# A change to a kernel

A Trainium2 kernel in raw Bass. Each change is traced through the code before it is run; then its result is given, and at the end why.

## The inputs

From the reference program:

~~~python
kernel_name = 'mk_adaln_d1_jaxref_r8_5775f3'
_drawn_inputs = setup_inputs
def setup_inputs(seed: int=0):
    np.random.seed(seed)
    _w = jnp.asarray
    def _L0_attn_setup():
        import jax, jax.numpy as jnp
        import numpy as np
        DT = 1.0
        N_HEAD = 16
        key = jax.random.key(seed)
        ks = jax.random.split(key, 10)
        B, T, D = (2, 256, 128)
        s = 1.0 / np.sqrt(D)
        return {'x': jax.random.normal(ks[0], (B, T, D), dtype=jnp.float32), 'Wq': jax.random.uniform(ks[1], (D, D), jnp.float32, -s, s), 'bq': jnp.zeros((D,), jnp.float32), 'Wk': jax.random.uniform(ks[2], (D, D), jnp.float32, -s, s), 'bk': jnp.zeros((D,), jnp.float32), 'Wv': jax.random.uniform(ks[3], (D, D), jnp.float32, -s, s), 'bv': jnp.zeros((D,), jnp.float32), 'Wo': jax.random.uniform(ks[4], (D, D), jnp.float32, -s, s), 'bo': jnp.zeros((D,), jnp.float32), 'alpha': jnp.float32(0.01)}
    _L0_attn_in = _L0_attn_setup()
    def _L0_ffn_setup():
        import jax, jax.numpy as jnp
        import numpy as np
        B, S, D = (2, 256, 128)
        E, K, F = (16, 2, 64)
        FS = 128
        key = jax.random.key(seed)
        ks = jax.random.split(key, 8)
        def w(k, shape, fan_in):
            return jax.random.normal(k, shape, jnp.float32) / np.sqrt(fan_in).astype(np.float32)
        return {'x': jax.random.normal(ks[0], (B, S, D), jnp.float32), 'Wr': w(ks[1], (D, E), D), 'Wg': w(ks[2], (E, D, F), D), 'Wu': w(ks[3], (E, D, F), D), 'Wd': w(ks[4], (E, F, D), F), 'Sg': w(ks[5], (D, FS), D), 'Su': w(ks[6], (D, FS), D), 'Sd': w(ks[7], (FS, D), FS)}
    _L0_ffn_in = _L0_ffn_setup()
    _L0_c = _w((lambda *s: np.random.randn(*s).astype(np.float32) * 0.05)(8, 128))
    _L0_wmod = _w((lambda *s: np.random.randn(*s).astype(np.float32) * 0.05)(128, 6 * 128) * 128 ** (-0.5))
    _d = {'L0_attn_x': _L0_attn_in['x'], 'L0_attn_Wq': _L0_attn_in['Wq'], 'L0_attn_bq': _L0_attn_in['bq'], 'L0_attn_Wk': _L0_attn_in['Wk'], 'L0_attn_bk': _L0_attn_in['bk'], 'L0_attn_Wv': _L0_attn_in['Wv'], 'L0_attn_bv': _L0_attn_in['bv'], 'L0_attn_Wo': _L0_attn_in['Wo'], 'L0_attn_bo': _L0_attn_in['bo'], 'L0_attn_alpha': _L0_attn_in['alpha'], 'L0_ffn_Wr': _L0_ffn_in['Wr'], 'L0_ffn_Wg': _L0_ffn_in['Wg'], 'L0_ffn_Wu': _L0_ffn_in['Wu'], 'L0_ffn_Wd': _L0_ffn_in['Wd'], 'L0_ffn_Sg': _L0_ffn_in['Sg'], 'L0_ffn_Su': _L0_ffn_in['Su'], 'L0_ffn_Sd': _L0_ffn_in['Sd'], 'L0_c': _L0_c, 'L0_wmod': _L0_wmod}
    _x0 = _d['L0_attn_x']
    _d['L0_attn_x'] = jax.random.normal(jax.random.fold_in(jax.random.key(seed), 1), (8, 256, 128), dtype=_x0.dtype)
    del _x0
    return _d
def setup_inputs(seed=0):
    import zlib
    import numpy as np
    out = dict(_drawn_inputs(seed))
    spreads = {'L0_attn_bq': (0.0, 0.8),
     'L0_attn_bk': (0.0, 0.8),
     'L0_attn_bv': (0.0, 0.564),
     'L0_attn_bo': (0.0, 0.313)}
    factors = {'L0_attn_Wq': 8.0,
     'L0_attn_Wk': 8.0,
     'L0_attn_Wv': 8.0,
     'L0_attn_Wo': 3.802,
     'L0_ffn_Wr': 3.323,
     'L0_ffn_Wg': 3.324,
     'L0_ffn_Wu': 3.144,
     'L0_ffn_Wd': 3.139}
    for name, (base, spread) in spreads.items():
        noise = np.random.default_rng([zlib.crc32(name.encode()), seed]).standard_normal(out[name].shape)
        drawn = base * np.exp(spread * noise) if base else spread * noise
        out[name] = jnp.asarray(drawn.astype(out[name].dtype))
    for name, factor in factors.items():
        out[name] = (out[name] * factor).astype(out[name].dtype)
    return out
~~~

## The kernel

This version passes the check below. Parts that the changes do not touch are left out, as marked.

~~~python
from contextlib import ExitStack
import numpy as np
import concourse.bass as bass
from concourse import mybir
F32 = mybir.dt.float32
F32R = mybir.dt.float32r
BF16 = mybir.dt.bfloat16
ALU = mybir.AluOpType
ACT = mybir.ActivationFunctionType
AX_X = mybir.AxisListType.X
P = 128
NB, SEQ, D = 8, 256, 128
HEADS, HD = 16, 8
E, FE, FS = 16, 64, 128
EPS = 1e-5
CHUNK = 512
NCHUNK = NB * SEQ // CHUNK
TT = CHUNK // P
BPC = CHUNK // SEQ
QUAD = 4
NG = HEADS // QUAD
STEPS = BPC * HEADS
QUADS = STEPS // QUAD
SLOTS = 4
VW, VD = 32, 9
NU = E * FE // P + FS // P
ROUTED = NU - 1
STACK = SLOTS * 16
PAIR = QUAD // 2
RING = 2 * QUAD
SB = QUAD
FR = 3
GU = 4
LAG_D = 3
NEG = -3.0e38
HUGE = 3.0e38
Q_HI, Q_LO, K_LO, K_HI = range(4)
SLOT_BLOCKS = ((Q_HI, K_HI), (Q_HI, K_LO), (Q_LO, K_HI), (Q_LO, K_LO))
SPLITS = ((), (), (0,), (1, 2), (3,), (4, 5), (6,), (7, 8))
W_Q, W_K, W_V, W_O = range(4)
B_Q, B_K, B_V, B_O = range(4)
SA, CA1, SB_, CB1, GA, GB = range(6)
def build(nc, x, c_t, w_attn, vecs, alpha, w_r, w_gu, w_d, w_mod, lag, ident, out):
    x_v = x.rearrange("(n p) d -> p n d", p=P)
    out_v = out.rearrange("(n p) d -> p n d", p=P)
    cw_dram = nc.dram_tensor("cw_dram", [NCHUNK, E, CHUNK], F32)
    with ExitStack() as ctx:
        def sb(name, shape, dt=F32):
            return ctx.enter_context(nc.sbuf_tensor(name, shape, dt))
        def sem(name):
            return ctx.enter_context(nc.semaphore(name))
# ... lines 52 to 54 left out
        wa_sb = sb("wa_sb", [P, 4, D])
        vec_sb = sb("vec_sb", [P, 4])
        wr_sb = sb("wr_sb", [P, E])
        wgu_sb = sb("wgu_sb", [P, NU, 2, P])
        wgu_hi = sb("wgu_hi", [P, NU, 2, P], F32R)
        wgu_lo = sb("wgu_lo", [P, NU, 2, P], F32R)
        wd_sb = sb("wd_sb", [P, NU, D])
        wd_hi = sb("wd_hi", [P, NU, D], F32R)
        wd_lo = sb("wd_lo", [P, NU, D], F32R)
        wmod_sb = sb("wmod_sb", [P, 6, D])
        ct_sb, silu_c = sb("ct_sb", [P, NB]), sb("silu_c", [P, NB])
        mod_t = sb("mod_t", [P, 6, NB])
        gate_s, gate_m = sb("gate_s", [P, 2, NB]), sb("gate_m", [P, 2, NB])
        bo2, ga_bo = sb("bo2", [P, 1]), sb("ga_bo", [P, NB])
        nhalf = sb("nhalf", [P, TT])
        x_all = sb("x_all", [P, NCHUNK * TT, D])
        stats, mv, var_e, rstd = (sb("stats", [P, TT, 6]), sb("mv", [P, TT, 2]),
                                  sb("var_e", [P, TT]), sb("rstd", [P, TT]))
        stats2, mv2, var_e2, rstd2 = (sb("stats2", [P, TT, 6]), sb("mv2", [P, TT, 2]),
                                      sb("var_e2", [P, TT]), sb("rstd2", [P, TT]))
        xn, xn2 = sb("xn", [P, TT, D]), sb("xn2", [P, TT, D])
        nmean, nmr = sb("nmean", [P, TT]), sb("nmr", [P, TT])
        nmean2, nmr2 = sb("nmean2", [P, TT]), sb("nmr2", [P, TT])
# ... lines 78 to 80 left out
        qk = sb("qk", [P, 4, CHUNK], F32R)
        qk_st = sb("qk_st", [P, 2, NG, CHUNK], F32R)
# ... lines 83 to 102 left out
        bank = [ctx.enter_context(nc.psum_tensor(f"bank{i}", [P, CHUNK], F32)) for i in range(8)]
        ps_s, ps_t, ps_o, ps_m = bank[0:SB], bank[SB:SB + 2], bank[6], bank[7]
        ps_gu, ps_y, ps_x = bank[0:GU], bank[GU:GU + 2], bank[6]
        s = {n: sem(n) for n in (
            "ld_x0 ld_x ld_mod ld_attn ld_decay ld_ffn nalpha_ok decay_raw decay_ok silu_ok modt_mm modt_ok "
            "bo_mm bo_ok gate_a gate_b gate_c gate_ok gabo_ok vone_ok pool_init lg_init whi_ok wlo_ok "
            "stats_ok mv_ok vare_ok rstd_ok nmean_ok nmr_ok xn_ok lnt_done h_ok qk_mm qk_hi_ok qk_lo_ok v_mm v_ok "
            "s_done ttr_done nd_done t_done exp_done pv_done ot_ok c_done rs_ok norm_ok "
# ... lines 111 to 115 left out
        s_st = [sem(f"stacked{g}") for g in range(NG)]
        s_cwb = [sem(f"cwb_in{u}") for u in range(ROUTED)]
        s_out = sem("out_written")
        block = ctx.enter_context(nc.Block())
        def of_chunk(ap, c):
            return ap[:, c, :]
        def xs_of(c):
            return x_all[:, c * TT:c * TT + TT, :]
        def seq_cols(b):
            return slice(b * SEQ, b * SEQ + SEQ)
        @block.sync
        def _(sp):
            sp.dma_start(x_all[:, 0:TT, :], x_v[:, 0:TT, :]).then_inc(s["ld_x0"], 16)
            for ap, dram in ((ct_sb[:], c_t), (wmod_sb[:], w_mod)):
                sp.dma_start(ap, dram).then_inc(s["ld_mod"], 16)
            for ap, dram in ((id_f[:], ident), (wa_sb[:], w_attn), (vec_sb[:], vecs)):
                sp.dma_start(ap, dram).then_inc(s["ld_attn"], 16)
            for ap, dram in ((decay[:], lag), (alpha_sb[:], alpha.to_broadcast([P, 1]))):
                sp.dma_start(ap, dram).then_inc(s["ld_decay"], 16)
            sp.dma_start(x_all[:, TT:, :], x_v[:, TT:, :]).then_inc(s["ld_x"], 16)
            for ap, dram in ((wr_sb[:], w_r), (wgu_sb[:], w_gu), (wd_sb[:], w_d)):
                sp.dma_start(ap, dram).then_inc(s["ld_ffn"], 16)
            def stack(c, g):
                if g == 0 or c == 0:
                    sp.wait_ge(s["qk_lo_ok"], c * 2 + 2)
                if c:
                    sp.wait_ge(s["s_done"], (c - 1) * STEPS + 8 * g + 8)
                for slot, (bq, bk) in enumerate(SLOT_BLOCKS):
                    sp.dma_start(qk_st[slot:P:SLOTS, :, g, :].bitcast(F32),
                                 qk[32 * g:32 * g + 32, bq:bk + 1:bk - bq, :].bitcast(F32)).then_inc(s_st[g], 16)
            def weights_out(c):
                sp.wait_ge(s["cwt_ok"], c + 1)
                sp.dma_start(cw_dram[c], cw_t[:]).then_inc(s["cw_out"], 16)
            def weights_in(c, u):
                if c:
                    sp.wait_ge(s["mul_done"], (c - 1) * ROUTED + u + 1)
                for k in range(2):
                    e = 2 * u + k
                    sp.dma_start(cwb[k * FE:k * FE + FE, u, :],
                                 cw_dram[c, e:e + 1, :].to_broadcast([FE, CHUNK])).then_inc(s_cwb[u], 16)
            for c in range(NCHUNK):
                for g in range(NG):
                    stack(c, g)
            weights_out(0)
            sp.wait_ge(s["cw_out"], 16)
            for u in range(ROUTED):
                weights_in(0, u)
            weights_out(1)
            for c in range(NCHUNK):
                for u in range(ROUTED):
                    if c + 1 < NCHUNK:
                        if u == 0:
                            sp.wait_ge(s["cw_out"], 16 * (c + 2))
                        weights_in(c + 1, u)
                    if u == 5 and c:
                        sp.wait_ge(s["y_added"], c)
                        sp.dma_start(out_v[:, (c - 1) * TT:c * TT, :], xs_of(c - 1)).then_inc(s_out, 16)
                if c + 2 < NCHUNK:
                    weights_out(c + 2)
            c = NCHUNK - 1
            sp.wait_ge(s["y_added"], c + 1)
            sp.dma_start(out_v[:, c * TT:c * TT + TT, :], xs_of(c)).then_inc(s_out, 16)
            sp.wait_ge(s_out, 16 * NCHUNK)
        @block.gpsimd
        def _(pool):
            nc.gpsimd.memset(nhalf[:], -0.5).then_inc(s["pool_init"], 1)
            nc.gpsimd.memset(lg[:], NEG).then_inc(s["lg_init"], 1)
            def rstd_of(c, mv_, var_, rstd_, ready, mid, done):
                pool.wait_ge(s[ready], c + 1)
                nc.gpsimd.tensor_scalar(var_[:], mv_[:, :, 1], 1.0, EPS, ALU.mult, ALU.add).then_inc(s[mid], 1)
                pool.wait_ge(s[mid], c + 1)
                nc.gpsimd.tensor_tensor(rstd_[:], var_[:], nhalf[:], ALU.pow).then_inc(s[done], 1)
            def shift_of(c, mv_, nmean_, rstd_, nmr_, ready, mid, done):
                nc.gpsimd.tensor_scalar(nmean_[:], mv_[:, :, 0], -1.0, None, ALU.mult).then_inc(s[mid], 1)
                pool.wait_ge(s[ready], c + 1)
                pool.wait_ge(s[mid], c + 1)
                nc.gpsimd.tensor_tensor(nmr_[:], nmean_[:], rstd_[:], ALU.mult).then_inc(s[done], 1)
            def ln1(c):
                rstd_of(c, mv, var_e, rstd, "mv_ok", "vare_ok", "rstd_ok")
                shift_of(c, mv, nmean, rstd, nmr, "rstd_ok", "nmean_ok", "nmr_ok")
            def ln2(c):
                rstd_of(c, mv2, var_e2, rstd2, "mv2_ok", "vare2_ok", "rstd2_ok")
                shift_of(c, mv2, nmean2, rstd2, nmr2, "rstd2_ok", "nmean2_ok", "nmr2_ok")
            def negdiff(i, q):
                for n in range(QUAD * q, QUAD * q + QUAD):
                    pool.wait_ge(s["ttr_done"], i * STEPS + n + 1)
                    for t in range(BPC):
                        last = nc.gpsimd.tensor_scalar(sc[:, n % RING, t, :], sc[:, n % RING, t, :], -1.0,
                                                       mx[:, n % RING, t:t + 1], ALU.mult, ALU.add)
                    last.then_inc(s["nd_done"], 1)
            def chunk(i):
                for q in range(QUADS):
                    negdiff(i, q)
                    if q == 0 and i < NCHUNK - 1:
                        ln1(i + 1)
                    if q == (4 if i == NCHUNK - 1 else 6) and i:
                        ln2(i - 1)
            pool.wait_ge(s["pool_init"], 1)
            ln1(0)
            nc.gpsimd.memset(v_one[:], 0.0).then_inc(s["pool_init"], 1)
            pool.wait_ge(s["pool_init"], 2)
            for k in range(2):
                cells = v_one[:, k, 0:TT * HEADS * VW].rearrange("p (a w) -> p a w", w=VW)
                nc.gpsimd.memset(cells[:, :, VD + HD:VD + HD + 1], 1.0).then_inc(s["vone_ok"], 1)
            for i in range(NCHUNK):
                chunk(i)
            for i in range(NCHUNK):
                for u in range(NU):
                    pool.wait_ge(s["ahi_ok"], i * NU + u + 1)
                    nc.gpsimd.tensor_tensor(act_lo[:, u % FR, :], act[:, u % FR, :],
                                            act_hi[:, u % FR, :].bitcast(F32), ALU.subtract).then_inc(s["alo_ok"], 1)
                    if i == 0 and u == 6:
                        ln2(NCHUNK - 1)
        @block.scalar
        def _(act_e):
            def affine(dst, src, at, scale, bias):
                return nc.scalar.activation(dst, src, ACT.Identity, bias=bias[:, at:at + 1],
                                            scale=scale[:, at:at + 1])
            def h1(c):
                act_e.wait_ge(s["lnt_done"], c + 1)
                for b in range(BPC):
                    last = affine(h_t[:, seq_cols(b)], ps_m[:, seq_cols(b)], c * BPC + b,
                                  mod_t[:, CA1, :], mod_t[:, SA, :])
                last.then_inc(s["h_ok"], 1)
            def xn_of(c, rstd_, nmr_, dst, ready, done, tiles=range(TT)):
                act_e.wait_ge(s[ready], c + 1)
                for t in tiles:
                    last = nc.scalar.activation(dst[:, t, :], x_all[:, c * TT + t, :], ACT.Identity,
                                                bias=nmr_[:, t:t + 1], scale=rstd_[:, t:t + 1])
                if tiles[-1] == TT - 1:
                    last.then_inc(s[done], 1)
            def qk_hi_of(c, i, ps):
                act_e.wait_ge(s["qk_mm"], c * 2 + i + 1)
                if c and i == 0:
                    act_e.wait_ge(s_st[NG - 1], c * STACK)
                nc.scalar.activation(qk[:, (Q_HI, K_HI)[i], :], ps[:], ACT.Identity,
                                     bias=vec_sb[:, (B_Q, B_K)[i]:(B_Q, B_K)[i] + 1],
                                     scale=1.0).then_inc(s["qk_hi_ok"], 1)
            def v_take(c, ps):
                act_e.wait_ge(s["v_mm"], c + 1)
                if c > 1:
                    act_e.wait_ge(s["pv_done"], (c - 1) * QUADS)
                cells = v_one[:, c % 2, 0:TT * HEADS * VW].rearrange("p (a w) -> p a w", w=VW)
                nc.scalar.activation(cells[:, :, VD:VD + HD], ps[:].rearrange("p (a d) -> p a d", d=HD),
                                     ACT.Copy).then_inc(s["v_ok"], 1)
# ... lines 261 to 275 left out
            def gated(c):
                act_e.wait_ge(s["wo_done"], c + 1)
                for b in range(BPC):
                    last = affine(res_t[:, seq_cols(b)], ps_m[:, seq_cols(b)], c * BPC + b, mod_t[:, GA, :], ga_bo)
                last.then_inc(s["rt_ok"], 1)
            def h2(c, parts=(0, 1)):
                act_e.wait_ge(s["ln2t_done"], c + 1)
                for k in parts:
                    dst, done = ((h2_t[:], "h2t_ok"), (of_chunk(h2_hi, c), "h2hi_ok"))[k]
                    for b in range(BPC):
                        last = affine(dst[:, seq_cols(b)], ps_m[:, seq_cols(b)], c * BPC + b,
                                      mod_t[:, CB1, :], mod_t[:, SB_, :])
                    last.then_inc(s[done], 1)
            def router_exp(c):
                act_e.wait_ge(s["ls_ok"], c + 1)
                nc.scalar.activation(ex[:], ex[:], ACT.Exp).then_inc(s["ex_ok"], 1)
            def weights_take(c):
                act_e.wait_ge(s["cwt_done"], c + 1)
                if c:
                    act_e.wait_ge(s["cw_out"], 16 * c)
                nc.scalar.activation(cw_t[:], ps_m[0:E, :], ACT.Copy).then_inc(s["cwt_ok"], 1)
            def split(k):
                if k == 0:
                    act_e.wait_ge(s["ld_ffn"], 48)
                nc.scalar.activation(wgu_hi[:, k, :, :], wgu_sb[:, k, :, :], ACT.Copy)
                nc.scalar.activation(wd_hi[:, k, :], wd_sb[:, k, :], ACT.Copy).then_inc(s["whi_ok"], 1)
# ... lines 302 to 307 left out
            def late(i, q):
                prev, nxt = i > 0, i < NCHUNK - 1
                if q == 0 and i > 1:
                    h2(i - 2)
                if q == 1 and prev:
                    out_t(i - 1, 1)
                if q == 2 and nxt:
                    h1(i + 1)
                if q == 3 and nxt:
                    qk_hi_of(i + 1, 0, ps_m)
                if q == 2 and not nxt:
                    attn_take(i - 1)
                if q == 6 and not nxt:
                    h2(i - 1)
                if q == 4 and prev and nxt:
                    gated(i - 1)
                if q == 5:
                    out_t(i, 0)
                if q == 6 and nxt:
                    v_take(i + 1, ps_m)
                if q == (7 if nxt else 5) and i > 1:
                    weights_take(i - 2)
            def chunk(i):
                prev, nxt = i > 0, i < NCHUNK - 1
                for q in range(QUADS):
                    early(i, q)
                    if q:
                        exps(i, q - 1, 0)
                    elif prev:
                        exps(i - 1, QUADS - 1, 0)
                    late(i, q)
                    if q:
                        exps(i, q - 1, 1)
                    elif prev:
                        exps(i - 1, QUADS - 1, 1)
                    if q == (7 if nxt else 5) and prev:
                        xn_of(i - 1, rstd2, nmr2, xn2, "nmr2_ok", "xn2_ok")
                    if q == 1 and nxt:
                        xn_of(i + 1, rstd, nmr, xn, "nmr_ok", "xn_ok")
                    if q == 3 and i > 1:
                        router_exp(i - 2)
                    if not prev:
                        for k in SPLITS[q]:
                            split(k)
            act_e.wait_ge(s["ld_mod"], 32)
            nc.scalar.activation(silu_c[:], ct_sb[:], ACT.Silu).then_inc(s["silu_ok"], 1)
            act_e.wait_ge(s["ld_decay"], 32)
            act_e.wait_ge(s["nalpha_ok"], 1)
            nc.scalar.activation(decay[:], decay[:], ACT.Exp, scale=nalpha[:, 0:1]).then_inc(s["decay_raw"], 1)
            act_e.wait_ge(s["modt_ok"], 2)
            h1(0)
            qk_hi_of(0, 0, ps_m)
            qk_hi_of(0, 1, ps_t[0])
            act_e.wait_ge(s["vone_ok"], 2)
            v_take(0, ps_t[1])
            act_e.wait_ge(s["gabo_ok"], 1)
            for i in range(NCHUNK):
                chunk(i)
# ... lines 366 to 368 left out
            def upper(i, u):
                act_e.wait_ge(s["act_ok"], i * NU + u + 1)
                if i or u >= FR:
                    act_e.wait_ge(s["down_done"], i * NU + u + 1 - FR)
                nc.scalar.activation(act_hi[:, u % FR, :], act[:, u % FR, :], ACT.Copy).then_inc(s["ahi_ok"], 1)
            def y_gated(c):
                act_e.wait_ge(s["down_done"], c * NU + NU)
                for b in range(BPC):
                    at = c * BPC + b
                    last = nc.scalar.activation(y_t[:, seq_cols(b)], ps_y[c % 2][:, seq_cols(b)], ACT.Identity,
                                                scale=mod_t[:, GB, at:at + 1])
                last.then_inc(s["yt_ok"], 1)
            c = NCHUNK - 1
            for i in range(NCHUNK):
                for u in range(NU):
# ... lines 384 to 386 left out
                    if u < ROUTED:
                        nc.scalar.activation(gate[:], gate[:], ACT.Silu).then_inc(s["silu_done"], 1)
                    else:
                        if n > 1:
                            act_e.wait_ge(s["act_ok"], n - 1)
                        nc.scalar.activation(gate_u[:, n % 2, :], gate[:], ACT.Silu).then_inc(s["silu_done"], 1)
                    if u:
                        upper(i, u - 1)
# ... lines 395 to 398 left out
                    if i == 0:
# ... lines 400 to 404 left out
                            gated(c)
                        if u == 5:
                            weights_take(c - 1)
                        if u >= 7:
                            xn_of(c, rstd2, nmr2, xn2, "nmr2_ok", "xn2_ok", ((0, 1), (2, 3))[u - 7])
                    if i == 1:
                        if u in (1, 2):
                            h2(c, (u - 1,))
                        if u == 8:
                            router_exp(c)
                    if i == 2 and u == 2:
                        weights_take(c)
            upper(c, NU - 1)
            y_gated(c)
        @block.vector
        def _(dve):
            def ln_stats(c, st, sem_st):
                for t in range(TT):
                    last = nc.vector.bn_stats(st[:, t, :], x_all[:, c * TT + t, :])
                last.then_inc(s[sem_st], 1)
            def ln_mean(c, st, mv_, sem_st, sem_mv):
                dve.wait_ge(s[sem_st], c + 1)
                for t in range(TT):
                    last = nc.vector.bn_aggr(mv_[:, t, :], st[:, t, :])
                last.then_inc(s[sem_mv], 1)
            def ln_apply0():
                dve.wait_ge(s["rstd_ok"], 1)
                for t in range(TT):
                    last = nc.vector.tensor_scalar(xn[:, t, :], x_all[:, t, :], mv[:, t, 0:1], rstd[:, t:t + 1],
                                                   ALU.subtract, ALU.mult)
                last.then_inc(s["xn_ok"], 1)
            def qk_lo_of(c, i, ps):
                dve.wait_ge(s["qk_hi_ok"], c * 2 + i + 1)
                bias = vec_sb[:, (B_Q, B_K)[i]:(B_Q, B_K)[i] + 1]
                nc.vector.scalar_tensor_tensor(qk[:, (Q_LO, K_LO)[i], :], ps[:], bias,
                                               qk[:, (Q_HI, K_HI)[i], :].bitcast(F32), ALU.add,
                                               ALU.subtract).then_inc(s["qk_lo_ok"], 1)
# ... lines 442 to 457 left out
            def h2_lo_of(c):
                dve.wait_ge(s["h2hi_ok"], c + 1)
                nc.vector.tensor_tensor(of_chunk(h2_lo, c), h2_t[:], of_chunk(h2_hi, c).bitcast(F32),
                                        ALU.subtract).then_inc(s["h2lo_ok"], 1)
# ... lines 462 to 497 left out
            def head(i, n):
                dve.wait_ge(s["s_done"], i * STEPS + n + 1)
                if i or n >= RING:
                    dve.wait_ge(s["t_done"], i * STEPS + n - RING + 1)
                for t in range(BPC):
                    last = nc.vector.tensor_tensor_reduce(
                        sc[:, n % RING, t, :], ps_s[n % SB][:, t * SEQ:t * SEQ + SEQ], decay[:, t, :],
                        1.0, NEG, ALU.mult, ALU.max, mx[:, n % RING, t:t + 1])
                last.then_inc(s["ttr_done"], 1)
            def route_a(c):
                r_take(c)
                r_top(c)
            def route_b(c):
                r_shift(c)
                r_fill(c)
                r_strike(c)
            def route_c(c):
                r_sum(c)
                r_inverse(c)
                r_keep(c)
                r_weight(c)
            def split(k):
                dve.wait_ge(s["whi_ok"], k + 1)
                nc.vector.tensor_tensor(wgu_lo[:, k, :, :], wgu_sb[:, k, :, :],
                                        wgu_hi[:, k, :, :].bitcast(F32), ALU.subtract)
                nc.vector.tensor_tensor(wd_lo[:, k, :], wd_sb[:, k, :], wd_hi[:, k, :].bitcast(F32),
                                        ALU.subtract).then_inc(s["wlo_ok"], 1)
# ... lines 525 to 533 left out
            def late(i, q):
                prev, nxt = i > 0, i < NCHUNK - 1
                if q == 0 and nxt:
                    if not prev:
                        dve.wait_ge(s["ld_x"], 16)
                    ln_stats(i + 1, stats, "stats_ok")
                    ln_mean(i + 1, stats, mv, "stats_ok", "mv_ok")
                if q == 5 and nxt:
                    qk_lo_of(i + 1, 1, ps_m)
                if q == (6 if nxt else 4) and prev:
                    ln_stats(i - 1, stats2, "stats2_ok")
                    ln_mean(i - 1, stats2, mv2, "stats2_ok", "mv2_ok")
                if q == 7 and not nxt:
                    h2_lo_of(i - 1)
                    route_a(i - 1)
                    route_b(i - 1)
                if i > 1:
                    if q == 1:
                        route_a(i - 2)
                        h2_lo_of(i - 2)
                    if q == 2:
                        route_b(i - 2)
                    if q == (4 if nxt else 3):
                        route_c(i - 2)
            def chunk(i):
                for q in range(QUADS):
                    head(i, QUAD * q)
                    early(i, q)
                    for n in range(QUAD * q + 1, QUAD * q + QUAD):
                        head(i, n)
                    late(i, q)
                    if i == 0:
                        for k in SPLITS[q]:
                            split(k)
            dve.wait_ge(s["ld_x0"], 16)
            ln_stats(0, stats, "stats_ok")
            ln_mean(0, stats, mv, "stats_ok", "mv_ok")
            dve.wait_ge(s["ld_decay"], 32)
            nc.vector.tensor_scalar(nalpha[:], alpha_sb[:], -1.0, None, ALU.mult).then_inc(s["nalpha_ok"], 1)
            dve.wait_ge(s["modt_mm"], 1)
            nc.vector.tensor_copy(mod_t[:, SA:SB_ + 1:SB_ - SA, :],
                                  ps_s[0][:, 0:2 * NB].rearrange("p (m b) -> p m b", m=2)).then_inc(s["modt_ok"], 1)
            nc.vector.tensor_scalar(mod_t[:, CA1:CB1 + 1:CB1 - CA1, :],
                                    ps_s[0][:, 2 * NB:4 * NB].rearrange("p (m b) -> p m b", m=2),
                                    1.0, None, ALU.add).then_inc(s["modt_ok"], 1)
            ln_apply0()
            gate = mod_t[:, GA:GB + 1, :]
            nc.vector.tensor_copy(gate, ps_s[0][:, 4 * NB:6 * NB].rearrange("p (m b) -> p m b", m=2)).then_inc(s["gate_a"], 1)
            dve.wait_ge(s["gate_a"], 1)
            nc.vector.tensor_scalar(gate_s[:], gate, 0.0, 2.0, ALU.is_ge, ALU.mult).then_inc(s["gate_b"], 1)
            dve.wait_ge(s["gate_b"], 1)
            nc.vector.tensor_scalar(gate_s[:], gate_s[:], -1.0, None, ALU.add).then_inc(s["gate_b"], 1)
            dve.wait_ge(s["gate_b"], 2)
            nc.vector.tensor_tensor(gate_m[:], gate, gate_s[:], ALU.mult).then_inc(s["gate_c"], 1)
            dve.wait_ge(s["gate_c"], 1)
            nc.vector.scalar_tensor_tensor(gate, gate_m[:], 0.25, gate_s[:], ALU.max, ALU.mult).then_inc(s["gate_ok"], 1)
            dve.wait_ge(s["decay_raw"], 1)
            nc.vector.tensor_scalar(decay[:], decay[:], float(HD) ** -0.5, None, ALU.mult).then_inc(s["decay_ok"], 1)
            qk_lo_of(0, 0, ps_m)
            qk_lo_of(0, 1, ps_t[0])
            dve.wait_ge(s["bo_mm"], 1)
            nc.vector.tensor_tensor(bo2[:], ps_s[1][:, 0:1], vec_sb[:, B_O:B_O + 1], ALU.add).then_inc(s["bo_ok"], 1)
            dve.wait_ge(s["bo_ok"], 1)
            dve.wait_ge(s["gate_ok"], 1)
            nc.vector.tensor_scalar(ga_bo[:], mod_t[:, GA, :], bo2[:, 0:1], None, ALU.mult).then_inc(s["gabo_ok"], 1)
            dve.wait_ge(s["lg_init"], 1)
            dve.wait_ge(s["decay_ok"], 1)
            for i in range(NCHUNK):
                chunk(i)
            def y_add(c):
                dve.wait_ge(s["yx_done"], c + 1)
                nc.vector.tensor_tensor(xs_of(c), xs_of(c), ps_x[:].rearrange("p (t d) -> p t d", t=TT),
                                        ALU.add).then_inc(s["y_added"], 1)
            c = NCHUNK - 1
            for i in range(NCHUNK):
                for u in range(NU):
# ... lines 610 to 620 left out
                    nc.vector.tensor_tensor(act[:, r, :], gate_u[:, n % 2, :], (gate if u < ROUTED else up)[:],
                                            ALU.mult).then_inc(s["act_ok"], 1)
                    if i and u == 5:
                        y_add(i - 1)
# ... lines 625 to 632 left out
                            ln_stats(c, stats2, "stats2_ok")
                            ln_mean(c, stats2, mv2, "stats2_ok", "mv2_ok")
                    if i == 1:
                        if u == 3:
                            h2_lo_of(c)
                        if u == 5:
                            route_a(c)
                        if u == 6:
                            route_b(c)
                    if i == 2 and u == 0:
                        route_c(c)
            y_add(c)
        @block.tensor
        def _(pe):
            def mm(o, l, r, start=True, stop=True, check=True, transpose=False):
                return nc.tensor.matmul(o, l, r, start=start, stop=stop, skip_group_check=not check,
                                        is_transpose=transpose or None)
            def transpose4(dst, src):
                for t in range(TT):
                    last = mm(dst[:, t * P:t * P + P], src[:, t, :], id_f[:], transpose=True)
                return last
            def tiles(ap):
                return ap[:].rearrange("p (t k) -> p t k", t=TT)
            def lnt(c):
                pe.wait_ge(s["xn_ok"], c + 1)
                transpose4(ps_m, xn).then_inc(s["lnt_done"], 1)
            def project(c, i, ps):
                pe.wait_ge(s["h_ok"], c + 1)
                mm(ps[:], wa_sb[:, (W_Q, W_K)[i], :], h_t[:]).then_inc(s["qk_mm"], 1)
            def project_v(c, ps):
                pe.wait_ge(s["h_ok"], c + 1)
                for t in range(TT):
                    last = mm(ps[:, t * P:t * P + P], h_t[:, t * P:t * P + P], wa_sb[:, W_V, :])
                last.then_inc(s["v_mm"], 1)
# ... lines 667 to 679 left out
            def turn(i, q, half):
                for n in range(QUAD * q + PAIR * half, QUAD * q + PAIR * half + PAIR):
                    pe.wait_ge(s["nd_done"], i * STEPS + n + 1)
                    if i or n >= 2:
                        pe.wait_ge(s["exp_done"], i * STEPS + n - 1)
                    for kt in range(BPC):
                        for qt in range(BPC):
                            at = kt * SEQ + qt * P
                            last = mm(ps_t[n % 2][:, at:at + P], sc[:, n % RING, qt, kt * P:kt * P + P], id_f[:],
                                      transpose=True)
                    last.then_inc(s["t_done"], 1)
# ... lines 691 to 716 left out
            def ln2t(c):
                pe.wait_ge(s["xn2_ok"], c + 1)
                transpose4(ps_m, xn2).then_inc(s["ln2t_done"], 1)
            def router(c):
                pe.wait_ge(s["h2t_ok"], c + 1)
                pe.wait_ge(s["h2hi_ok"], c + 1)
                for t in range(TT):
                    last = mm(ps_m[:, t * E:t * E + E], h2_t[:, t * P:t * P + P], wr_sb[:])
                last.then_inc(s["r_done"], 1)
            def weights_turn(c):
                pe.wait_ge(s["cw_ok"], c + 1)
                for t in range(TT):
                    last = mm(ps_m[0:E, t * P:t * P + P], cw[:, t, :], id_f[:], transpose=True)
                last.then_inc(s["cwt_done"], 1)
# ... lines 731 to 760 left out
            def late(i, q):
                nxt = i < NCHUNK - 1
                if q == 0 and i > 1:
                    if i > 2:
                        pe.wait_ge(s["cwt_ok"], i - 2)
                    else:
                        pe.wait_ge(s["norm_ok"], 2 * i - 1)
                    ln2t(i - 2)
                if q == 1 and i > 1:
                    router(i - 2)
                if q == 2 and nxt:
                    if i:
                        pe.wait_ge(s["norm_ok"], 2 * i)
                    else:
                        pe.wait_ge(s["qk_lo_ok"], 2)
                    lnt(i + 1)
                if q == 3 and nxt:
                    if i:
                        pe.wait_ge(s["at_ok"], i)
                    project(i + 1, 0, ps_m)
                if not nxt:
                    if q == 2:
                        attn_turn(i - 1)
                    if q == 3:
                        res_turn(i - 1)
                    if q == 5:
                        pe.wait_ge(s["x2_ok"], i)
                        weights_turn(i - 2)
                    if q == 6:
                        pe.wait_ge(s["norm_ok"], 2 * i + 1)
                        ln2t(i - 1)
                    if q == 7:
                        router(i - 1)
                if q == 4 and i and nxt:
                    pe.wait_ge(s["qk_lo_ok"], 2 * i + 3)
                    project_o(i - 1)
                if q == 6 and nxt:
                    if i:
                        pe.wait_ge(s["x2_ok"], i)
                    else:
                        pe.wait_ge(s["qk_lo_ok"], 4)
                    project_v(i + 1, ps_m)
                if q == 7 and i > 1 and nxt:
                    pe.wait_ge(s["norm_ok"], 2 * i + 1)
                    weights_turn(i - 2)
            def chunk(i):
                for q in range(QUADS):
                    scores(i, q)
                    early(i, q)
                    if q:
                        turn(i, q - 1, 0)
                    elif i:
                        turn(i - 1, QUADS - 1, 0)
                    if q > 1:
                        values(i, q - 2)
                    elif i:
                        values(i - 1, QUADS - 2 + q)
                    late(i, q)
                    if q:
                        turn(i, q - 1, 1)
                    elif i:
                        turn(i - 1, QUADS - 1, 1)
            pe.wait_ge(s["ld_mod"], 32)
            pe.wait_ge(s["silu_ok"], 1)
            for k, m in enumerate((0, 3, 1, 4, 2, 5)):
                last = mm(ps_s[0][:, k * NB:k * NB + NB], wmod_sb[:, m, :], silu_c[:])
            last.then_inc(s["modt_mm"], 1)
            pe.wait_ge(s["ld_attn"], 48)
            mm(ps_s[1][:, 0:1], wa_sb[:, W_O, :], vec_sb[:, B_V:B_V + 1]).then_inc(s["bo_mm"], 1)
            lnt(0)
            project(0, 0, ps_m)
            project(0, 1, ps_t[0])
            project_v(0, ps_t[1])
            pe.wait_ge(s["gabo_ok"], 1)
            pe.wait_ge(s["v_ok"], 1)
            for i in range(NCHUNK):
                chunk(i)
# ... lines 838 to 840 left out
            pe.wait_ge(s["wlo_ok"], NU)
            def part(i, u, half, done):
                dst, hi, lo = ps_gu[(2 * (i * NU + u) + half) % GU], of_chunk(h2_hi, i), of_chunk(h2_lo, i)
                mm(dst[:], wgu_hi[:, u, half, :], hi, stop=False)
                mm(dst[:], wgu_lo[:, u, half, :], hi, start=False, stop=False)
                mm(dst[:], wgu_hi[:, u, half, :], lo, start=False).then_inc(s[done], 1)
            def down(i, u):
                pe.wait_ge(s["alo_ok"], i * NU + u + 1)
# ... lines 849 to 860 left out
            for i in range(NCHUNK):
                if i:
                    pe.wait_ge(s["h2lo_ok"], i + 1)
                for u in range(NU):
# ... lines 865 to 888 left out
                            pe.wait_ge(s["x2_ok"], c + 1)
                            weights_turn(c - 1)
                    if i == 1:
                        if u == 1:
                            pe.wait_ge(s["cwt_ok"], c)
                            ln2t(c)
                        if u == 4:
                            router(c)
                    if i == 2 and u == 2:
                        pe.wait_ge(s["lg_ok"], c + 1)
                        weights_turn(c)
            for u in range(NU - LAG_D, NU):
                down(c, u)
            y_turn(c)
_OUT = ("out_0_dram", (NB * SEQ, D))
def kernel(**inputs):
# ... lines 905 to 911 left out
    w_gu = np.stack([by_unit(a["Wg"], a["Sg"]), by_unit(a["Wu"], a["Su"])], axis=2)
    w_d = np.concatenate([a["Wd"].reshape(E // 2, P, D), a["Sd"].reshape(1, P, D)]).transpose(1, 0, 2)
    def by_slot(w):
        return w.reshape(NG, QUAD, HD, *w.shape[1:]).swapaxes(0, 1).reshape(w.shape)
# ... lines 916 to 927 left out
    args = [nc.dram_tensor(k, v.shape, mybir.dt.from_np(v.dtype), kind="ExternalInput").ap()
            for k, v in arrays.items()]
    args.append(nc.dram_tensor(_OUT[0], _OUT[1], F32, kind="ExternalOutput").ap())
# ... lines 931 to 934 left out
~~~

## The check

Each version is built for the chip and then run in the instruction-level simulator with its race detector on. The run must end, and the outputs must be finite and agree with the reference within bounds. A version can fail by a data race, a semaphore race, a deadlock, NaN or inf, wrong values, a read of memory that it has not written, or a refusal by the build. The simulator fills memory that was never written with NaN and refuses most reads of bytes that still belong to an earlier tile.

## Change 1, to the kernel above

~~~diff
--- before.py
+++ after.py
@@ -36,10 +36,11 @@
 HUGE = 3.0e38
 Q_HI, Q_LO, K_LO, K_HI = range(4)
 SLOT_BLOCKS = ((Q_HI, K_HI), (Q_HI, K_LO), (Q_LO, K_HI), (Q_LO, K_LO))
-SPLITS = ((), (), (0,), (1, 2), (3,), (4, 5), (6,), (7, 8))
+SPLITS = ((), (0,), (1,), (2, 3), (4,), (5, 6), (7, 8), ())
 W_Q, W_K, W_V, W_O = range(4)
 B_Q, B_K, B_V, B_O = range(4)
 SA, CA1, SB_, CB1, GA, GB = range(6)
+GA_IN, SB_IN, CB_IN, GB_IN = range(2, 6)
 def build(nc, x, c_t, w_attn, vecs, alpha, w_r, w_gu, w_d, w_mod, lag, ident, out):
     x_v = x.rearrange("(n p) d -> p n d", p=P)
     out_v = out.rearrange("(n p) d -> p n d", p=P)
@@ -104,7 +105,7 @@
         ps_s, ps_t, ps_o, ps_m = bank[0:SB], bank[SB:SB + 2], bank[6], bank[7]
         ps_gu, ps_y, ps_x = bank[0:GU], bank[GU:GU + 2], bank[6]
         s = {n: sem(n) for n in (
-            "ld_x0 ld_x ld_mod ld_attn ld_decay ld_ffn nalpha_ok decay_raw decay_ok silu_ok modt_mm modt_ok "
+            "ld_x0 ld_x ld_mod ld_mod_b ld_attn ld_decay ld_ffn nalpha_ok decay_raw decay_ok silu_ok modt_mm modt_ok modb_mm modb_ok "
             "bo_mm bo_ok gate_a gate_b gate_c gate_ok gabo_ok vone_ok pool_init lg_init whi_ok wlo_ok "
             "stats_ok mv_ok vare_ok rstd_ok nmean_ok nmr_ok xn_ok lnt_done h_ok qk_mm qk_hi_ok qk_lo_ok v_mm v_ok "
             "s_done ttr_done nd_done t_done exp_done pv_done ot_ok c_done rs_ok norm_ok "
@@ -121,28 +122,38 @@
             return ap[:, c, :]
         def xs_of(c):
             return x_all[:, c * TT:c * TT + TT, :]
+        def stack_slot(eng, g, slot):
+            bq, bk = SLOT_BLOCKS[slot]
+            eng.dma_start(qk_st[slot:P:SLOTS, :, g, :].bitcast(F32),
+                          qk[32 * g:32 * g + 32, bq:bk + 1:bk - bq, :].bitcast(F32)).then_inc(s_st[g], 16)
         def seq_cols(b):
             return slice(b * SEQ, b * SEQ + SEQ)
         @block.sync
         def _(sp):
             sp.dma_start(x_all[:, 0:TT, :], x_v[:, 0:TT, :]).then_inc(s["ld_x0"], 16)
-            for ap, dram in ((ct_sb[:], c_t), (wmod_sb[:], w_mod)):
+            for ap, dram in ((ct_sb[:], c_t), (wmod_sb[:, SA:CA1 + 1, :], w_mod[:, SA:CA1 + 1, :])):
                 sp.dma_start(ap, dram).then_inc(s["ld_mod"], 16)
+            sp.dma_start(wmod_sb[:, GA_IN:, :], w_mod[:, GA_IN:, :]).then_inc(s["ld_mod_b"], 16)
             for ap, dram in ((id_f[:], ident), (wa_sb[:], w_attn), (vec_sb[:], vecs)):
                 sp.dma_start(ap, dram).then_inc(s["ld_attn"], 16)
             for ap, dram in ((decay[:], lag), (alpha_sb[:], alpha.to_broadcast([P, 1]))):
                 sp.dma_start(ap, dram).then_inc(s["ld_decay"], 16)
             sp.dma_start(x_all[:, TT:, :], x_v[:, TT:, :]).then_inc(s["ld_x"], 16)
-            for ap, dram in ((wr_sb[:], w_r), (wgu_sb[:], w_gu), (wd_sb[:], w_d)):
-                sp.dma_start(ap, dram).then_inc(s["ld_ffn"], 16)
+            def load_ffn():
+                for ap, dram in ((wr_sb[:], w_r), (wgu_sb[:], w_gu), (wd_sb[:], w_d)):
+                    sp.dma_start(ap, dram).then_inc(s["ld_ffn"], 16)
             def stack(c, g):
-                if g == 0 or c == 0:
+                if g == 0 and c:
                     sp.wait_ge(s["qk_lo_ok"], c * 2 + 2)
                 if c:
                     sp.wait_ge(s["s_done"], (c - 1) * STEPS + 8 * g + 8)
-                for slot, (bq, bk) in enumerate(SLOT_BLOCKS):
-                    sp.dma_start(qk_st[slot:P:SLOTS, :, g, :].bitcast(F32),
-                                 qk[32 * g:32 * g + 32, bq:bk + 1:bk - bq, :].bitcast(F32)).then_inc(s_st[g], 16)
+                for slot in range(SLOTS):
+                    stack_slot(sp, g, slot)
+            def stack_first():
+                sp.wait_ge(s["qk_hi_ok"], 2)
+                stack_slot(sp, 0, 0)
+                sp.wait_ge(s["qk_lo_ok"], 2)
+                stack_slot(sp, 0, 1)
             def weights_out(c):
                 sp.wait_ge(s["cwt_ok"], c + 1)
                 sp.dma_start(cw_dram[c], cw_t[:]).then_inc(s["cw_out"], 16)
@@ -155,7 +166,12 @@
                                  cw_dram[c, e:e + 1, :].to_broadcast([FE, CHUNK])).then_inc(s_cwb[u], 16)
             for c in range(NCHUNK):
                 for g in range(NG):
-                    stack(c, g)
+                    if c == 0 and g == 0:
+                        stack_first()
+                    else:
+                        stack(c, g)
+                    if c == 0 and g == 1:
+                        load_ffn()
             weights_out(0)
             sp.wait_ge(s["cw_out"], 16)
             for u in range(ROUTED):
@@ -180,22 +196,28 @@
         def _(pool):
             nc.gpsimd.memset(nhalf[:], -0.5).then_inc(s["pool_init"], 1)
             nc.gpsimd.memset(lg[:], NEG).then_inc(s["lg_init"], 1)
-            def rstd_of(c, mv_, var_, rstd_, ready, mid, done):
+            def rstd_of(c, mv_, var_, rstd_, nmean_, ready, mid, done, neg, shifted):
                 pool.wait_ge(s[ready], c + 1)
                 nc.gpsimd.tensor_scalar(var_[:], mv_[:, :, 1], 1.0, EPS, ALU.mult, ALU.add).then_inc(s[mid], 1)
+                if c:
+                    pool.wait_ge(s[shifted], c)
+                nc.gpsimd.tensor_scalar(nmean_[:], mv_[:, :, 0], -1.0, None, ALU.mult).then_inc(s[neg], 1)
                 pool.wait_ge(s[mid], c + 1)
                 nc.gpsimd.tensor_tensor(rstd_[:], var_[:], nhalf[:], ALU.pow).then_inc(s[done], 1)
-            def shift_of(c, mv_, nmean_, rstd_, nmr_, ready, mid, done):
-                nc.gpsimd.tensor_scalar(nmean_[:], mv_[:, :, 0], -1.0, None, ALU.mult).then_inc(s[mid], 1)
+            def shift_of(c, nmean_, rstd_, nmr_, ready, mid, done):
                 pool.wait_ge(s[ready], c + 1)
                 pool.wait_ge(s[mid], c + 1)
                 nc.gpsimd.tensor_tensor(nmr_[:], nmean_[:], rstd_[:], ALU.mult).then_inc(s[done], 1)
             def ln1(c):
-                rstd_of(c, mv, var_e, rstd, "mv_ok", "vare_ok", "rstd_ok")
-                shift_of(c, mv, nmean, rstd, nmr, "rstd_ok", "nmean_ok", "nmr_ok")
+                rstd_of(c, mv, var_e, rstd, nmean, "mv_ok", "vare_ok", "rstd_ok", "nmean_ok", "nmr_ok")
+                shift_of(c, nmean, rstd, nmr, "rstd_ok", "nmean_ok", "nmr_ok")
             def ln2(c):
-                rstd_of(c, mv2, var_e2, rstd2, "mv2_ok", "vare2_ok", "rstd2_ok")
-                shift_of(c, mv2, nmean2, rstd2, nmr2, "rstd2_ok", "nmean2_ok", "nmr2_ok")
+                ln2_root(c)
+                ln2_shift(c)
+            def ln2_root(c):
+                rstd_of(c, mv2, var_e2, rstd2, nmean2, "mv2_ok", "vare2_ok", "rstd2_ok", "nmean2_ok", "nmr2_ok")
+            def ln2_shift(c):
+                shift_of(c, nmean2, rstd2, nmr2, "rstd2_ok", "nmean2_ok", "nmr2_ok")
             def negdiff(i, q):
                 for n in range(QUAD * q, QUAD * q + QUAD):
                     pool.wait_ge(s["ttr_done"], i * STEPS + n + 1)
@@ -211,12 +233,12 @@
                     if q == (4 if i == NCHUNK - 1 else 6) and i:
                         ln2(i - 1)
             pool.wait_ge(s["pool_init"], 1)
-            ln1(0)
             nc.gpsimd.memset(v_one[:], 0.0).then_inc(s["pool_init"], 1)
             pool.wait_ge(s["pool_init"], 2)
             for k in range(2):
                 cells = v_one[:, k, 0:TT * HEADS * VW].rearrange("p (a w) -> p a w", w=VW)
                 nc.gpsimd.memset(cells[:, :, VD + HD:VD + HD + 1], 1.0).then_inc(s["vone_ok"], 1)
+            ln1(0)
             for i in range(NCHUNK):
                 chunk(i)
             for i in range(NCHUNK):
@@ -225,7 +247,9 @@
                     nc.gpsimd.tensor_tensor(act_lo[:, u % FR, :], act[:, u % FR, :],
                                             act_hi[:, u % FR, :].bitcast(F32), ALU.subtract).then_inc(s["alo_ok"], 1)
                     if i == 0 and u == 6:
-                        ln2(NCHUNK - 1)
+                        ln2_root(NCHUNK - 1)
+                    if i == 0 and u == 7:
+                        ln2_shift(NCHUNK - 1)
         @block.scalar
         def _(act_e):
             def affine(dst, src, at, scale, bias):
@@ -351,13 +375,18 @@
                             split(k)
             act_e.wait_ge(s["ld_mod"], 32)
             nc.scalar.activation(silu_c[:], ct_sb[:], ACT.Silu).then_inc(s["silu_ok"], 1)
+            act_e.wait_ge(s["modt_ok"], 2)
+            h1(0)
             act_e.wait_ge(s["ld_decay"], 32)
             act_e.wait_ge(s["nalpha_ok"], 1)
             nc.scalar.activation(decay[:], decay[:], ACT.Exp, scale=nalpha[:, 0:1]).then_inc(s["decay_raw"], 1)
-            act_e.wait_ge(s["modt_ok"], 2)
-            h1(0)
             qk_hi_of(0, 0, ps_m)
             qk_hi_of(0, 1, ps_t[0])
+            act_e.wait_ge(s["qk_hi_ok"], 2)
+            act_e.wait_ge(s["qk_lo_ok"], 1)
+            stack_slot(act_e, 0, 2)
+            act_e.wait_ge(s["qk_lo_ok"], 2)
+            stack_slot(act_e, 0, 3)
             act_e.wait_ge(s["vone_ok"], 2)
             v_take(0, ps_t[1])
             act_e.wait_ge(s["gabo_ok"], 1)
@@ -405,15 +434,16 @@
                             gated(c)
                         if u == 5:
                             weights_take(c - 1)
-                        if u >= 7:
-                            xn_of(c, rstd2, nmr2, xn2, "nmr2_ok", "xn2_ok", ((0, 1), (2, 3))[u - 7])
                     if i == 1:
-                        if u in (1, 2):
-                            h2(c, (u - 1,))
-                        if u == 8:
+                        if u < 2:
+                            xn_of(c, rstd2, nmr2, xn2, "nmr2_ok", "xn2_ok", ((0, 1), (2, 3))[u])
+                        if u in (4, 5):
+                            h2(c, (u - 4,))
+                    if i == 2:
+                        if u == 1:
                             router_exp(c)
-                    if i == 2 and u == 2:
-                        weights_take(c)
+                        if u == 5:
+                            weights_take(c)
             upper(c, NU - 1)
             y_gated(c)
         @block.vector
@@ -562,23 +592,23 @@
                     for n in range(QUAD * q + 1, QUAD * q + QUAD):
                         head(i, n)
                     late(i, q)
-                    if i == 0:
-                        for k in SPLITS[q]:
+                    if i == 0 and q:
+                        for k in SPLITS[q - 1]:
                             split(k)
             dve.wait_ge(s["ld_x0"], 16)
             ln_stats(0, stats, "stats_ok")
             ln_mean(0, stats, mv, "stats_ok", "mv_ok")
+            dve.wait_ge(s["modt_mm"], 1)
+            nc.vector.tensor_copy(mod_t[:, SA, :], ps_s[0][:, 0:NB]).then_inc(s["modt_ok"], 1)
+            nc.vector.tensor_scalar(mod_t[:, CA1, :], ps_s[0][:, NB:2 * NB], 1.0, None, ALU.add).then_inc(s["modt_ok"], 1)
+            ln_apply0()
             dve.wait_ge(s["ld_decay"], 32)
             nc.vector.tensor_scalar(nalpha[:], alpha_sb[:], -1.0, None, ALU.mult).then_inc(s["nalpha_ok"], 1)
-            dve.wait_ge(s["modt_mm"], 1)
-            nc.vector.tensor_copy(mod_t[:, SA:SB_ + 1:SB_ - SA, :],
-                                  ps_s[0][:, 0:2 * NB].rearrange("p (m b) -> p m b", m=2)).then_inc(s["modt_ok"], 1)
-            nc.vector.tensor_scalar(mod_t[:, CA1:CB1 + 1:CB1 - CA1, :],
-                                    ps_s[0][:, 2 * NB:4 * NB].rearrange("p (m b) -> p m b", m=2),
-                                    1.0, None, ALU.add).then_inc(s["modt_ok"], 1)
-            ln_apply0()
+            dve.wait_ge(s["modb_mm"], 1)
+            nc.vector.tensor_copy(mod_t[:, SB_, :], ps_s[1][:, 0:NB]).then_inc(s["modb_ok"], 1)
+            nc.vector.tensor_scalar(mod_t[:, CB1, :], ps_s[1][:, NB:2 * NB], 1.0, None, ALU.add).then_inc(s["modb_ok"], 1)
             gate = mod_t[:, GA:GB + 1, :]
-            nc.vector.tensor_copy(gate, ps_s[0][:, 4 * NB:6 * NB].rearrange("p (m b) -> p m b", m=2)).then_inc(s["gate_a"], 1)
+            nc.vector.tensor_copy(gate, ps_s[1][:, 2 * NB:4 * NB].rearrange("p (m b) -> p m b", m=2)).then_inc(s["gate_a"], 1)
             dve.wait_ge(s["gate_a"], 1)
             nc.vector.tensor_scalar(gate_s[:], gate, 0.0, 2.0, ALU.is_ge, ALU.mult).then_inc(s["gate_b"], 1)
             dve.wait_ge(s["gate_b"], 1)
@@ -592,7 +622,7 @@
             qk_lo_of(0, 0, ps_m)
             qk_lo_of(0, 1, ps_t[0])
             dve.wait_ge(s["bo_mm"], 1)
-            nc.vector.tensor_tensor(bo2[:], ps_s[1][:, 0:1], vec_sb[:, B_O:B_O + 1], ALU.add).then_inc(s["bo_ok"], 1)
+            nc.vector.tensor_tensor(bo2[:], ps_s[2][:, 0:1], vec_sb[:, B_O:B_O + 1], ALU.add).then_inc(s["bo_ok"], 1)
             dve.wait_ge(s["bo_ok"], 1)
             dve.wait_ge(s["gate_ok"], 1)
             nc.vector.tensor_scalar(ga_bo[:], mod_t[:, GA, :], bo2[:, 0:1], None, ALU.mult).then_inc(s["gabo_ok"], 1)
@@ -633,13 +663,13 @@
                             ln_stats(c, stats2, "stats2_ok")
                             ln_mean(c, stats2, mv2, "stats2_ok", "mv2_ok")
                     if i == 1:
-                        if u == 3:
+                        if u == 6:
                             h2_lo_of(c)
-                        if u == 5:
+                        if u == 7:
                             route_a(c)
-                        if u == 6:
+                        if u == 8:
                             route_b(c)
-                    if i == 2 and u == 0:
+                    if i == 2 and u == 3:
                         route_c(c)
             y_add(c)
         @block.tensor
@@ -822,15 +852,19 @@
                         turn(i - 1, QUADS - 1, 1)
             pe.wait_ge(s["ld_mod"], 32)
             pe.wait_ge(s["silu_ok"], 1)
-            for k, m in enumerate((0, 3, 1, 4, 2, 5)):
+            for k, m in enumerate((SA, CA1)):
                 last = mm(ps_s[0][:, k * NB:k * NB + NB], wmod_sb[:, m, :], silu_c[:])
             last.then_inc(s["modt_mm"], 1)
+            pe.wait_ge(s["ld_mod_b"], 16)
+            for k, m in enumerate((SB_IN, CB_IN, GA_IN, GB_IN)):
+                last = mm(ps_s[1][:, k * NB:k * NB + NB], wmod_sb[:, m, :], silu_c[:])
+            last.then_inc(s["modb_mm"], 1)
             pe.wait_ge(s["ld_attn"], 48)
-            mm(ps_s[1][:, 0:1], wa_sb[:, W_O, :], vec_sb[:, B_V:B_V + 1]).then_inc(s["bo_mm"], 1)
             lnt(0)
             project(0, 0, ps_m)
             project(0, 1, ps_t[0])
             project_v(0, ps_t[1])
+            mm(ps_s[2][:, 0:1], wa_sb[:, W_O, :], vec_sb[:, B_V:B_V + 1]).then_inc(s["bo_mm"], 1)
             pe.wait_ge(s["gabo_ok"], 1)
             pe.wait_ge(s["v_ok"], 1)
             for i in range(NCHUNK):
@@ -889,12 +923,12 @@
                             pe.wait_ge(s["x2_ok"], c + 1)
                             weights_turn(c - 1)
                     if i == 1:
-                        if u == 1:
+                        if u == 3:
                             pe.wait_ge(s["cwt_ok"], c)
                             ln2t(c)
-                        if u == 4:
+                        if u == 6:
                             router(c)
-                    if i == 2 and u == 2:
+                    if i == 2 and u == 5:
                         pe.wait_ge(s["lg_ok"], c + 1)
                         weights_turn(c)
             for u in range(NU - LAG_D, NU):
~~~

### Trace

1. The diff in order.
 - `SPLITS` is reshaped and `GA_IN, SB_IN, CB_IN, GB_IN` are added.
 - Semaphores `ld_mod_b`, `modb_mm` and `modb_ok` are added.
 - `stack_slot` is factored out. `w_mod` loads in two parts, and the FFN loads move behind `stack(0, 1)`. Group 0 of chunk 0 is stacked by SP (slots 0, 1) and ACT (slots 2, 3).
 - Pool: `nmean_` moves into `rstd_of`, `ln1(0)` moves behind the `v_one` memsets, and the last `ln2` is split over u 6 and 7.
 - ACT: `h1(0)` goes ahead of the decay Exp, and the tail steps come later.
 - DVE: splits lag one quad, modulation reads use `ps_s[0]` and `ps_s[1]`, `bo2` reads `ps_s[2]`, and the tail is later.
 - PE: modulation uses two groups, the `bo` matmul moves, and the tail is later.

2. Is the modulation mapping kept? The old order `(0, 3, 1, 4, 2, 5)` filled mod_t indices 0,2 from inputs 0,3; indices 1,3 from 1,4; indices 4,5 from 2,5. So the inputs are SA=0, CA=1, GA=2, SB=3, CB=4, GB=5. The new names are GA_IN=2, SB_IN=3, CB_IN=4, GB_IN=5. Bank 0 columns 0:8 and 8:16 hold inputs 0 and 1, read into SA and CA1. Bank 1 holds 3, 4, 2, 5 at 0, 8, 16, 24, read as SB_, CB1 and gates from `2 * NB:4 * NB`. Every value matches. Each matmul starts its own columns; the Trainium skill says a start clears bits and not data, so earlier columns survive.

3. Loads: ACT and PE wait `ld_mod` 32, which is ct plus inputs 0:2. PE waits `ld_mod_b` 16 before inputs 2:6. Both semaphores reach exactly those totals.

4. Nobody waits `modb_ok`. Can ACT read SB_ or CB1 too early in `h2`? ACT waits `gabo_ok` before any chunk. That increment sits on a later DVE instruction, behind `modb_mm` and the gate chain, and the skill gives VectorE as strict FIFO. The same increment holds PE off banks 0, 1 and 2 before `scores`. `h1(0)` reads only SA and CA1, covered by `modt_ok` 2.

5. Is there a startup cycle? Pool does memsets, then `ln1(0)` on `mv_ok` 1. DVE passes `modt_mm`, then waits `rstd_ok` 1 and writes xn. PE issues both modulation groups, waits `ld_attn`, then transposes. ACT's `h1(0)` waits `lnt_done` 1. DVE meanwhile gives `nalpha_ok` and waits `modb_mm`. ACT then gives `decay_raw`; DVE goes on to `qk_lo_of`. ACT's `qk_lo_ok` waits need `qk_mm` 1 and 2, and its own `qk_hi_ok`, all issued before them. PE's `bo` matmul follows `project_v`, with no wait between. Nothing points backward.

6. Pool layer norm. `nmean_` for c overwrites what nmr(c-1) reads; `pool.wait_ge(s[shifted], c)` closes that. `var_` for c overwrites the pow input of c-1; the previous `shift_of` waited `rstd_ok` c. pow still waits `vare_ok` c+1. nmr waits both `rstd_ok` and `nmean_ok`.
 Could DVE's `ln_mean(1)` overwrite mv while nmean(0) reads it, since the `vone_ok` increments no longer follow that read? nmean(0) is now issued before the rstd(0) pow. Each Q7 is strict FIFO and completion covers all eight, so `rstd_ok` 1, which `ln_apply0` awaits, follows the nmean read. Closed by `dve.wait_ge(s["rstd_ok"], 1)`.

7. Split stacking, block by block: slot 0 reads blocks 0,3 after `qk_hi_ok` 2; slot 1 reads 0,2 after `qk_lo_ok` 2; slot 2 reads 1,3 after `qk_hi_ok` 2 and `qk_lo_ok` 1; slot 3 reads 1,2 after `qk_lo_ok` 2. All sources are complete. Slot 0's DMA may run while DVE writes blocks 1 and 2, but its step of 3 skips them. Slot 2's step of 2 skips block 2, which DVE may be writing. The bytes are disjoint. The destinations interleave partitions, also disjoint. SP and ACT are legal DMA issuers.

8. `s_st[0]` now takes increments from two queues. Can a partial sum satisfy a reader? The four DMAs total 64 = STACK, and the next increments come from `stack(1, 0)` behind `s_done` 8. A wait for 64 therefore needs all four, whichever queue finishes first. The wait inside `scores` is not printed. For `qk_hi_of(1, 0)`, PE's `project(1, 0)` comes at q 3, after scores of group 0, so the ACT-issued reads are behind its `qk_mm` 3, given that group's wait; no printed line touches it.

9. `stack(0, g)` for g 1 to 3 lost its wait, but `stack_first` on the same SP stream already waited `qk_hi_ok` 2 and `qk_lo_ok` 2. For c≥1, g 0 waits `c * 2 + 2` as before.

10. FFN loads and splits. Loads are issued after `stack(0, 1)`, which depends on no chunk work. ACT splits 0; 1; 2,3; 4; 5,6; 7,8 at q 1 to 6, the first behind `ld_ffn` 48. DVE takes `SPLITS[q - 1]` at q 2 to 7. That is nine pieces, so `whi_ok` and `wlo_ok` reach NU = 9. `SPLITS[7]` is empty, so the missing DVE trip loses nothing.

11. Tail with c=3. Pool root at i0 u6 and shift at u7 give `nmr2_ok` 4. ACT at i1 u0,u1 writes xn2, the increment on tiles (2,3). PE at i1 u3 waits `cwt_ok` 3 and `xn2_ok` 4. ACT `h2` at u4,u5; PE `router` at u6; DVE `h2_lo_of` at u6, `route_a` at u7, `route_b` at u8; ACT `router_exp` i2 u1; DVE `route_c` i2 u3; PE `weights_turn` and ACT `weights_take` i2 u5. Each consumer's position is no earlier than its producer's. ps_m order stays take, transpose, h2, router, weights.

12. Does a ring block this? `upper(1, 4)`, needed before h2's second part, waits `down_done` 9+5-3=11. With LAG_D 3, PE by u6 has issued down through i1 u2, count 12, even with this u's down still to come; `down` and its placement are partly unseen. At i1 u1 `upper(1, 0)` needs 7, already given before PE stops at u3.

13. SP: `weights_out(3)` stands after iteration c=1, whose waits need `mul_done` of i=1 and `y_added` 1. It waits `cwt_ok` 4 from i2 u5. `weights_in(3, 0)` is needed only at i=3, and the chunk-2 weights are already issued. `h2lo_ok` 4 is first needed at i=3 and comes at i1 u6. `weights_take(3)` waits `cw_out` 48, issued at the end of SP iteration 0. No cycle.

14. Nothing printed fails. The riskiest new access is ACT's group 0 stacking beside SP's on one semaphore, closed by `act_e.wait_ge(s["qk_lo_ok"], 2)` for its last source and by `s_done` before any later increment of `s_st[0]`. The remaining doubt is in the unprinted waits. The forecast is a pass.

Verdict before the run: it passes the check (chance of passing: 85 in 100).

### Result

The version passed the check. It also gave the right result on a Trainium2 chip.

## Why change 1 passed

A near version failed with a data race:

~~~text
RaceCondition: Single-core race (core 0)
WRITE(mv) without proper synchronization with prior op READ(mv) which is Pool instruction #13, but this WRITE is only synchronized with Pool instructions through #12.
Prior Instruction I-266 :  PL TensorScalarPtr out=[dt.float32@nmean_set:[[4, 128], [1, 4]]] in=[dt.float32@mv_set:[[8, 128], [2, 4]], -1] op0=AluOpType.mult reverse0=False op1=AluOpType.bypass reverse1=False apply_transpose=False is_tensor_scalar_addr=False is_scalar_tensor_tensor=False is_tensor_tensor_scan=False negate_second_output=False  update:S[nmean_ok]++1
[cut]
~~~

From that version to this one:

~~~diff
--- before.py
+++ after.py
@@ -197,24 +197,26 @@
             nc.gpsimd.memset(nhalf[:], -0.5).then_inc(s["pool_init"], 1)
             nc.gpsimd.memset(lg[:], NEG).then_inc(s["lg_init"], 1)
-            def rstd_of(c, mv_, var_, rstd_, ready, mid, done):
+            def rstd_of(c, mv_, var_, rstd_, nmean_, ready, mid, done, neg, shifted):
                 pool.wait_ge(s[ready], c + 1)
                 nc.gpsimd.tensor_scalar(var_[:], mv_[:, :, 1], 1.0, EPS, ALU.mult, ALU.add).then_inc(s[mid], 1)
+                if c:
+                    pool.wait_ge(s[shifted], c)
+                nc.gpsimd.tensor_scalar(nmean_[:], mv_[:, :, 0], -1.0, None, ALU.mult).then_inc(s[neg], 1)
                 pool.wait_ge(s[mid], c + 1)
                 nc.gpsimd.tensor_tensor(rstd_[:], var_[:], nhalf[:], ALU.pow).then_inc(s[done], 1)
-            def shift_of(c, mv_, nmean_, rstd_, nmr_, ready, mid, done):
-                nc.gpsimd.tensor_scalar(nmean_[:], mv_[:, :, 0], -1.0, None, ALU.mult).then_inc(s[mid], 1)
+            def shift_of(c, nmean_, rstd_, nmr_, ready, mid, done):
                 pool.wait_ge(s[ready], c + 1)
                 pool.wait_ge(s[mid], c + 1)
                 nc.gpsimd.tensor_tensor(nmr_[:], nmean_[:], rstd_[:], ALU.mult).then_inc(s[done], 1)
             def ln1(c):
-                rstd_of(c, mv, var_e, rstd, "mv_ok", "vare_ok", "rstd_ok")
-                shift_of(c, mv, nmean, rstd, nmr, "rstd_ok", "nmean_ok", "nmr_ok")
+                rstd_of(c, mv, var_e, rstd, nmean, "mv_ok", "vare_ok", "rstd_ok", "nmean_ok", "nmr_ok")
+                shift_of(c, nmean, rstd, nmr, "rstd_ok", "nmean_ok", "nmr_ok")
             def ln2(c):
                 ln2_root(c)
                 ln2_shift(c)
             def ln2_root(c):
-                rstd_of(c, mv2, var_e2, rstd2, "mv2_ok", "vare2_ok", "rstd2_ok")
+                rstd_of(c, mv2, var_e2, rstd2, nmean2, "mv2_ok", "vare2_ok", "rstd2_ok", "nmean2_ok", "nmr2_ok")
             def ln2_shift(c):
-                shift_of(c, mv2, nmean2, rstd2, nmr2, "rstd2_ok", "nmean2_ok", "nmr2_ok")
+                shift_of(c, nmean2, rstd2, nmr2, "rstd2_ok", "nmean2_ok", "nmr2_ok")
             def negdiff(i, q):
                 for n in range(QUAD * q, QUAD * q + QUAD):
~~~

The fragile place is the first `mv` buffer. Pool reads `mv_[:, :, 0]` for `nmean_`. DVE overwrites `mv` in `ln_mean(i + 1, stats, mv, "stats_ok", "mv_ok")` at `late(0, 0)`. DVE's direct wait on Pool's chunk 0 layer norm is `dve.wait_ge(s["rstd_ok"], 1)` in `ln_apply0`.

In the near version `shift_of` issued the mean read after the pow that raises `rstd_ok`. The message says exactly this: the WRITE of `mv` is ordered only through Pool #12, while the READ with `update:S[nmean_ok]++1` is #13. Pool #12 is the pow: in the near version `ln1` calls `rstd_of`, whose last instruction is the pow, and then `shift_of`, whose first instruction is this read.

This version issues `nc.gpsimd.tensor_scalar(nmean_[:], mv_[:, :, 0], -1.0, None, ALU.mult)` ahead of the pow, so `rstd_ok` now covers the read.

The kernel before the change had the late read too. There `ln1(0)` preceded the `v_one` memsets, so `vone_ok` 2 followed the read. ACT waited for it before `v_take`, PE waited `v_ok`, and DVE waited `s_done` before `late(0, 0)`. Moving `ln1(0)` behind the memsets removed that chain.

The new early write of `nmean_` is kept behind its previous reader by `pool.wait_ge(s[shifted], c)`.

The rule, from the message: an engine's write must be synchronized past the last read of the bytes it overwrites.

The trace in hindsight. The forecast was right. Step 6 decided it: it asked about `ln_mean(1)` overwriting `mv`, saw that `vone_ok` no longer follows the read, and closed it with `rstd_ok` 1. That is the pair the near version's message names.

The recounted values hold: 64 for a stack, `s_done` 8, nine split pieces, `down_done` 11, 12 and 7, `cw_out` 48.

Step 8 rested on the unprinted wait in `scores`, and step 12 on unprinted `down` placement. The result settles both for the simulator, and the chip run gave the right result. Step 14 ranked the two-queue stacking as riskiest; the near version's run shows the `mv` read was at least as exposed.

To carry over. When an engine's block is moved past instructions whose semaphore other engines wait on, list each buffer read in the block and check that an increment the next writer still waits on, directly or through a chain of waits, is on that read or on a later compute instruction or drain of the same engine.
